# A change to a kernel

A Trainium2 kernel in raw Bass. Each change is traced through the code before it is run; then its result is given, and at the end why.

## The inputs

The reference program's inputs, by name, type and shape:

~~~text
L0_attn_a_x: float32 [2, 1024, 128]
L0_attn_a_w_qkv: float32 [384, 128]
L0_attn_a_w_proj: float32 [128, 128]
L0_attn_a_b_proj: float32 [128]
L0_attn_a_lambda_q1: float32 [4]
L0_attn_a_lambda_k1: float32 [4]
L0_attn_a_lambda_q2: float32 [4]
L0_attn_a_lambda_k2: float32 [4]
L0_attn_a_sub_norm_w: float32 [8]
L0_attn_b_Wq: float32 [128, 128]
L0_attn_b_Wk: float32 [128, 128]
L0_attn_b_Wv: float32 [128, 128]
L0_attn_b_Wo: float32 [128, 128]
L0_attn_b_bo: float32 [128]
L0_ffn_centroids: float32 [64, 128]
L0_ffn_expert_biases: float32 [64]
L0_ffn_Ws_up: float32 [128, 64]
L0_ffn_Ws_down: float32 [64, 128]
L0_ffn_W_up: float32 [64, 128, 64]
L0_ffn_W_down: float32 [64, 64, 128]
~~~

## The kernel

This version passes the check below. Parts that the changes do not touch are left out, as marked.

~~~python
from contextlib import ExitStack
import numpy as np
import concourse.bass as bass
from concourse import mybir
F32 = mybir.dt.float32
F32R = mybir.dt.float32r
BF16 = mybir.dt.bfloat16
ALU = mybir.AluOpType
ACT = mybir.ActivationFunctionType
AX_X = mybir.AxisListType.X
P = 128
BATCH, SEQ, DIM = 2, 1024, 128
NT = BATCH * SEQ // P
TB = SEQ // P
TOK = BATCH * SEQ
BANK = 512
NCH = TOK // BANK
SHIFTS = 4 * BANK // P
LN_EPS = 1e-5
HEADS_A = 16
HD_A = DIM // HEADS_A // 2
SUBS = 2 * HEADS_A
R = 4
GPB = SUBS // R
NG = BATCH * GPB
VD = 2 * HD_A
SCALE_A = HD_A ** -0.5
LAMBDA_INIT = 0.8 - 0.6 * float(np.exp(-0.3 * 0))
EPS_A = 1e-5
Q_SLOTS = (0, 0, 0, 1, 2, 1)
K_SLOTS = (2, 1, 0, 0, 0, 1)
SHIFT_ROW = HD_A * len(Q_SLOTS)
STRIP = 32
STACK_WRITES = 16 * 2 * (len(Q_SLOTS) + 1)
MAX_LOADS = 16 * 2 * R
QPG = 2 * TB
NQ = NG * QPG
LEAD = 12
BODY = 2 * QPG
HEAD_Q = 4
PRING = 4
SCORE_ORDER = (1, 3, 0, 2)
def max_tile(a):
    half, j = a // (2 * TB), a // 2 % TB
    return 2 * (j // 4) + a % 2, 4 * half + j % 4
HEADS_B = 16
HD_B = DIM // HEADS_B
SCALE_B = float(1.0 / np.sqrt(HD_B))
S0 = HEADS_B
S1 = SEQ // S0
E, F, TOPK = 64, 64, 8
PAIRS = E // 2
FULL = PAIRS // 2
WIDES = FULL + 1
LAG = 3
HPLACES = LAG + 1
ZSLOTS = 2
GSLOTS = 3
def max_pass_items():
    index = {}
    for g in range(-LEAD, NQ):
        for key in quad_items(g):
            index[key] = len(index)
    return index
def quad_items(g):
    items = []
    if 0 <= g + LEAD < NQ:
        items.append(("max", g + LEAD, 0))
    if (g + 3) % TB == 0 and 0 <= (g + 3) // TB < 2 * NG:
        items.append(("shift", (g + 3) // TB))
    if 0 <= g + LEAD < NQ:
        items.append(("max", g + LEAD, 1))
    return items
ITEM = max_pass_items()
def output_at(g):
    return (g - 10) // TB if g >= 10 and (g - 10) % TB == 0 and (g - 10) // TB < 2 * NG else None
def score_tiles():
    tiles = {}
    for g in range(NQ + 4):
        for p in range(R):
            if g < NQ:
                tiles["score", g, p] = len(tiles)
            if p == 1 and output_at(g) is not None:
                tiles["out", output_at(g)] = len(tiles)
    return tiles
TILE = score_tiles()
def ring_order(names):
    return {n: i for i, n in enumerate(names)}
A_ITEM = ring_order(["wT"] + [("xT", c) for c in range(NCH)] + [("va", c) for c in range(NCH)] + ["centT"])
D_ITEM = ring_order([("qk", j, c) for c in range(NCH) for j in range(2)])
SIDE = {
    NQ - 12: [("heads_T", 0)], NQ - 11: [("proj", 0), ("stats", ("f", 0))], NQ - 10: [("norm", ("f", 0))],
    NQ - 8: [("x_T", ("f", 0))], NQ - 7: [("affinity", 0)], NQ - 6: [("top", 0)], NQ - 5: [("sum", 0)], NQ - 4: [("gate_T", 0)],
    (0, 1): [("heads_T", 1)], (0, 3): [("proj", 1), ("stats", ("f", 1))], (0, 5): [("norm", ("f", 1))],
    (0, 7): [("x_T", ("f", 1))], (0, 8): [("affinity", 1)], (0, 10): [("top", 1)], (0, 12): [("sum", 1)],
    (0, 14): [("gate_T", 1), ("heads", 1)],
    (1, 2): [("heads_T", 2)], (1, 4): [("proj", 2), ("stats", ("f", 2))], (1, 5): [("y_T", 0), ("stats", ("b", 0))],
    (1, 6): [("norm", ("f", 2))], (1, 7): [("norm", ("b", 0))], (1, 8): [("x_T", ("f", 2))], (1, 9): [("affinity", 2)],
    (1, 10): [("heads_T", 3), ("x_T", ("b", 0))], (1, 11): [("top", 2)], (1, 12): [("proj", 3), ("stats", ("f", 3))],
    (1, 13): [("sum", 2)], (1, 14): [("norm", ("f", 3))], (1, 15): [("gate_T", 2)], (1, 16): [("x_T", ("f", 3))],
    (2, 0): [("affinity", 3)], (2, 2): [("top", 3)], (2, 4): [("sum", 3)], (2, 6): [("gate_T", 3)],
    (4, 1): [("top", 5)], (4, 3): [("sum", 5)], (4, 5): [("gate_T", 5)],
    (6, 1): [("top", 7)], (6, 3): [("sum", 7)], (6, 5): [("gate_T", 7)], (6, 7): [("y_T", 5)],
    (7, 5): [("y_T", 6)],
    (8, 0): [("y_T", 7)],
}
def also(where, *items):
    SIDE[where] = SIDE.get(where, []) + list(items)
for n, b in ((2, 0), (4, 1)):
    c, f = 2 * b + 1, 2 * b + NCH
    also((n, 4), ("y_T", n - 1), ("stats", ("b", c)))
    also((n, 6), ("norm", ("b", c)))
# ... lines 113 to 140 left out
def full_before(g):
    n, w = divmod(g, WIDES)
    return n * FULL + min(w, FULL)
def is_full(g):
    return g % WIDES < FULL
DVE_SIDE = ("proj", "stats", "norm", "y_T", "out_b", "top", "sum")
POOL_SIDE = ("stats", "x_T", "affinity", "top", "sum", "heads")
POOL_BUSY = 6
def works(where, stages):
    return any(st[0] in stages for st in SIDE.get(where, ()))
def low_on_pool(g):
    n, w = divmod(g + 1, WIDES)
    return g >= POOL_BUSY and (works((n, w), DVE_SIDE) and not works((n, w), POOL_SIDE) or not works((n, w), POOL_SIDE) and w % 3 == 0)
def lows_before(g, pool):
    return sum(low_on_pool(k) == pool for k in range(g))
SIDE_STEPS = sorted([k for k in SIDE if isinstance(k, int)]) + sorted([k for k in SIDE if not isinstance(k, int)])
BY_DVE = ("proj", "y_T", "out_b", "gram", "gram_k", "q_k", "energy", "mix_T", "v_mix")
BY_ACT = ("heads_T", "x_T", "affinity", "gate_T", "v_all")
SIDE_ITEMS = [(st, not isinstance(k, int)) for k in SIDE_STEPS for st in SIDE[k] if st[0] in BY_DVE + BY_ACT]
SIDE_ITEM = ring_order([st for st, _ in SIDE_ITEMS])
TAIL_ITEMS = sum(not late for _, late in SIDE_ITEMS)
FREED_DVE = ring_order([st for st, _ in SIDE_ITEMS if st[0] in BY_DVE])
FREED_ACT = ring_order([st for st, _ in SIDE_ITEMS if st[0] in BY_ACT])
SIDE_ORDER = [st for st, _ in SIDE_ITEMS]
LN = ring_order([("a", c) for c in range(NCH)] + [st[1] for k in SIDE_STEPS for st in SIDE[k] if st[0] == "stats"])
def score_banks():
    wide, bank = TILE["score", NQ - LEAD + 1, 0], []
    for n in range(len(TILE)):
        bank.append(4 + n % 3 if n < wide else 3 if n == wide else bank[n - 4])
    before = [max((m for m in range(max(0, n - 8), n) if bank[m] == bank[n]), default=None) for n in range(len(TILE))]
    return bank, before
SCORE_BANK, TILE_BEFORE = score_banks()
TAIL_BANK, SIDE_BANKS = 1, (5, 6, 7)
DOWN_BANK = 4
def side_bank(item):
    n = SIDE_ITEM[item]
    return TAIL_BANK if n < TAIL_ITEMS else SIDE_BANKS[n % 3]
def bank_before(item):
    n = SIDE_ITEM[item]
    return SIDE_ORDER[n - 1] if 0 < n <= TAIL_ITEMS else SIDE_ORDER[n - 3] if n >= TAIL_ITEMS + 3 else None
def chunk_of(key):
    return key[1] % NCH
def hybrid_layer(nc, x, w_qkv, w_proj, b_proj, lam_q1, lam_k1, lam_q2, lam_k2, sub_w,
                 w_q, w_k, w_v, w_o, b_o, cent, e_bias, ws_up, ws_down, w_up, w_down, out):
    ctx = ExitStack()
    with ctx:
        used = {}
        def sb(name, shape, dt=F32, where=ctx):
            used[where] = used.get(where, 0) + int(np.prod(shape[1:])) * (2 if dt == BF16 else 4)
            return where.enter_context(nc.sbuf_tensor(name, shape, dt))
        def sem(name):
            return ctx.enter_context(nc.semaphore(name))
        X = sb("X", [P, NT, DIM])
        XC = sb("XC", [P, NT, DIM])
        SQ = sb("SQ", [P, NT, DIM])
        XT = sb("XT", [P, TOK])
        raw = ExitStack()
        RAWU = sb("RAWU", [P, E * F], where=raw); RAWD = sb("RAWD", [P, PAIRS * DIM], where=raw)
        RAWSU = sb("RAWSU", [P, P], where=raw); RAWSD = sb("RAWSD", [P, DIM], where=raw)
        raw.close()
        WUL = sb("WUL", [P, E * F], F32R); WDL = sb("WDL", [P, PAIRS * DIM], F32R)
        WSUL = sb("WSUL", [P, P], F32R); WSDL = sb("WSDL", [P, DIM], F32R)
        WUH = sb("WUH", [P, E * F], F32R); WDH = sb("WDH", [P, PAIRS * DIM], F32R)
        WSUH = sb("WSUH", [P, P], F32R); WSDH = sb("WSDH", [P, DIM], F32R)
        ident = sb("ident", [P, P]); identb = sb("identb", [P, P], BF16)
        WT = sb("WT", [P, 4, DIM])
        CT = sb("CT", [P, E]); WVT = sb("WVT", [P, DIM])
        T8 = sb("T8", [P, HD_B]); H16 = sb("H16", [P, HEADS_B])
        BLK = sb("BLK", [P, DIM])
        WB = sb("WB", [P, 4, DIM])
        BPROJ = sb("BPROJ", [P, DIM]); BO = sb("BO", [P, DIM]); EBIAS = sb("EBIAS", [P, E])
        SUBW = sb("SUBW", [P, 2, VD])
        LAM = sb("LAM", [P, 4, HD_A]); lam_p = sb("lam_p", [P, 2, HD_A]); lam_s = sb("lam_s", [P, 2])
# ... lines 214 to 216 left out
        POWER = sb("POWER", [P, 1]); MINUS = sb("MINUS", [P, 1])
        top8 = sb("top8", [P, 4, TOPK]); wsum = sb("wsum", [P, 4]); wrec = sb("wrec", [P, 4])
        lam_e = sb("lam_e", [P, 2]); neg_lam = sb("neg_lam", [P, 1])
        VALL = XC[:].rearrange("p t c -> p (t c)").rearrange("p (g t v) -> p g t v", g=NG, t=TB)
        O = XT[:].rearrange("p (g t v) -> p g t v", g=NG, t=TB)
        kept = used[ctx]
        prep = ExitStack()
        PARTS = sb("PARTS", [P, 3, 2, TOK], BF16, where=prep)
        R1 = SQ[:, 0:2 * BANK // DIM, :].rearrange("p t c -> p (t c)").rearrange("p (j n) -> p j n", j=2)
        WQKV = sb("WQKV", [P, 3, DIM], where=prep); WPRJ = sb("WPRJ", [P, DIM], where=prep); CENT = sb("CENT", [E, DIM], where=prep)
        ZEROS = sb("ZEROS", [P, SEQ], BF16, where=prep); ONES = sb("ONES", [P, SEQ], BF16, where=prep)
        prep.close()
        attn = ExitStack()
        PR = sb("PR", [P, PRING, R, BANK], where=attn)
        KB = sb("KB", [P, 2, SEQ], BF16, where=attn)
        QB = sb("QB", [P, 2, SEQ], BF16, where=attn)
        VG = sb("VG", [P, 2, TB, 2, STRIP], where=attn)
        OTS = sb("OTS", [P, 2, BANK], where=attn)
        SHP = sb("SHP", [P, 2, 3 * SHIFTS], BF16, where=attn)
        SHT = sb("SHT", [3 * SHIFTS, 2, P], BF16, where=attn)
        ZERO = sb("ZERO", [P, SHIFTS], where=attn)
        QA = sb("QA", [P, 2, R // 2, SEQ], BF16, where=attn)
        KA = sb("KA", [P, 2, R // 2, BANK], BF16, where=attn)
        NEGMAX = sb("NEGMAX", [P, 2, SHIFTS], where=attn); SHR = sb("SHR", [P, SHIFTS], where=attn)
        OSB = sb("OSB", [P, 2, 4 * R, VD + 1], where=attn)
        ORC = sb("ORC", [P, 4 * R], where=attn); ORT = sb("ORT", [P, 4 * R], where=attn); TM = sb("TM", [P, 4 * R, VD], where=attn)
        attn.close()
        HF = sb("HF", [P, HPLACES, 2, BANK])
        HH = sb("HH", [P, HPLACES, 2, BANK], F32R); HL = sb("HL", [P, HPLACES, 2, BANK], F32R)
        YS = sb("YS", [P, BANK])
        GRAM = sb("GRAM", [P, BATCH, DIM]); GK = sb("GK", [P, BATCH, DIM])
        QK = sb("QK", [P, DIM]); QKR = sb("QKR", [P, HEADS_B])
        EN = sb("EN", [P, HEADS_B]); en_m = sb("en_m", [P, 1]); en_s = sb("en_s", [P, 1]); en_r = sb("en_r", [P, 1])
        MIXT = sb("MIXT", [P, DIM]); MIX = sb("MIX", [P, DIM]); VMIX = sb("VMIX", [P, BATCH, DIM])
        VP = sb("VP", [P, S0, S1]); RT = sb("RT", [P, SEQ])
# ... lines 252 to 254 left out
        XH = sb("XH", [P, TOK], F32R); XL = sb("XL", [P, TOK], F32R)
        CWT = sb("CWT", [E, 2, BANK]); GATE = sb("GATE", [P, GSLOTS, 2, BANK])
        assert used[ctx] <= 207 * 1024, used[ctx]
        CH = SQ[:, TB:TB + 4, 0:E]
        AFF, BI, EX, BR = (SQ[:, j:j + 2, :].rearrange("p t c -> p (t c)").rearrange("p (t e) -> p t e", e=E)
                           for j in (TB + 4, TB + 6, 0, 2))
        PS = ctx.enter_context(nc.psum_tensor("PS", [P, 8, BANK], F32))
        q_stack = nc.dram_tensor("q_stack", (NG, R, STRIP, SEQ), BF16, kind="Internal").ap()
        k_stack = nc.dram_tensor("k_stack", (NG, R, STRIP, SEQ), BF16, kind="Internal").ap()
        gate_d = nc.dram_tensor("gate_d", (2 * NCH, E, BANK), F32, kind="Internal").ap()
        mixed_d = nc.dram_tensor("mixed_d", (BATCH, S0, HD_B, HEADS_B, S1), F32, kind="Internal").ap()
        shift_d = nc.dram_tensor("shift_d", (2, 3, R, BANK), BF16, kind="Internal").ap()
# ... lines 267 to 279 left out
        kb_ld = [sem(f"kb_ld{u}") for u in range(2)]
        m_full, m_free, s_full, p_ready = (sem(n) for n in ("m_full", "m_free", "s_full", "p_ready"))
        av_done, o_evac, o_done, v_cp = (sem(n) for n in ("av_done", "o_evac", "o_done", "v_cp"))
        o_step = sem("o_step")
# ... lines 284 to 300 left out
        def evacuated(item):
            if item in FREED_DVE:
                return side_dve, FREED_DVE[item] + 1
            return side_act, FREED_ACT[item] + 1
        block = ctx.enter_context(nc.Block())
        @block.sync
        def _(sp):
# ... lines 308 to 317 left out
            def fill_shift_rows(b):
                for stack, fill in ((q_stack, ZEROS), (k_stack, ONES)):
                    rows = stack[b * GPB:(b + 1) * GPB, :, SHIFT_ROW:STRIP, :].rearrange("g r s n -> (g r) (s n)")
                    sp.dma_start(rows, fill[:].unsqueeze(1).to_broadcast([P, 2, SEQ])).then_inc(st_w[b], 16)
            def write_parts(b, part):
                for j, (stack, slots) in enumerate(((q_stack, Q_SLOTS), (k_stack, K_SLOTS))):
                    src = PARTS[:, part, j, b * SEQ:(b + 1) * SEQ]
                    places = [c for c, a in enumerate(slots) if a == part]
                    for c in places:
                        rows = stack[b * GPB:(b + 1) * GPB, :, HD_A * c:HD_A * (c + 1), :].rearrange("g r d n -> (g r) d n")
                        sp.dma_start(rows, src).then_inc(st_w[b], 16)
            def write_stacks(b):
                n = 2 * (NCH // BATCH) * (b + 1)
                for part, made in enumerate((qk_hi, qk_mid, qk_lo)):
                    sp.wait_ge(made, n)
                    write_parts(b, part)
# ... lines 334 to 342 left out
            def load_strips(stack, tile, u, g, there):
                sp.dma_start(tile[:, u, :], stack[g].rearrange("r s n -> (r s) n")).then_inc(there, 16)
            def load_max(u, g, keys=True):
                for rp in range(R // 2):
                    for h in range(2):
                        strips = slice(2 * STRIP * h, 2 * STRIP * (h + 1))
                        sp.dma_start(QA[strips, u, rp, :],
                                     q_stack[g, 2 * rp:2 * rp + 2].rearrange("r s n -> (r s) n")).then_inc(qa_ld[u], 16)
                        if not keys:
                            continue
                        sp.dma_start(KA[strips, u, rp, :],
                                     k_stack[g, 2 * rp:2 * rp + 2, :, h * BANK:(h + 1) * BANK].rearrange("r s n -> (r s) n")
                                     ).then_inc(qa_ld[u], 16)
# ... lines 356 to 365 left out
            def shift_rows(s, half):
                u, hs = s % 2, 2 * s + half
                sp.wait_ge(m_free, ITEM["shift", hs] + 1)
                sp.dma_start(shift_d[half].rearrange("a r (t n) -> (a r t) n", n=P), SHT[:, half, :]).then_inc(sh_w, 16)
                sp.wait_ge(sh_w, 48 * s + 16 * (half + 2))
                for r in range(R):
                    lo = STRIP * r + SHIFT_ROW
                    sp.dma_start(QB[lo:lo + 3, u, half * BANK:(half + 1) * BANK], shift_d[half, :, r, :]).then_inc(sh_r, 16)
            def group_loads(s, more):
                u = s % 2
                if s >= 2:
                    sp.wait_ge(s_full, TILE["score", QPG * (s - 1) - 1, R - 1] + 1)
                if s:
                    load_strips(q_stack, QB, u, s, sh_w)
                    load_strips(k_stack, KB, u, s, kb_ld[u])
                for half in range(2):
                    shift_rows(s, half)
                if more:
                    sp.wait_ge(m_full, ITEM["max", QPG * s + QPG - 1, 1] + 1)
                    load_max(u, s + 2)
            for s in range(NG):
                group_loads(s, s < NG - 2)
            rows_out = out.rearrange("b (n p) c -> p (b n) c", p=P)
            def mix_out(b):
                sp.wait_ge(*evacuated(("v_all", 2 * b + 1)))
                sp.dma_start(mixed_d[b].rearrange("i d a j -> (d a) i j"), VP[:]).then_inc(mix_w[b], 16)
            def mix_back(b):
                sp.wait_ge(mix_w[b], 16)
                if b:
                    sp.wait_ge(*evacuated(("out_b", 1)))
                sp.dma_start(RT[:], mixed_d[b].rearrange("i d a j -> (i d) (a j)")).then_inc(mix_r[b], 16)
            def store(c):
                sp.wait_ge(*evacuated(("y_T", NCH + c)))
                sp.dma_start(rows_out[:, 4 * c:4 * c + 4, :], X[:, 4 * c:4 * c + 4, :]).then_inc(stored, 16)
            def write_gates(n):
                sp.wait_ge(*evacuated(("gate_T", n)))
                sp.dma_start(gate_d[n], CWT[:, n % 2, :]).then_inc(gate_w, 16)
            write_gates(0)
            for n in range(2 * NCH):
                sp.wait_ge(gate_w, 16 * (n + 1))
                gates = gate_d[n].rearrange("(w u h) t -> w h u t", u=2, h=2)
                for w in range(FULL):
# ... lines 408 to 415 left out
                    if (n, w) in ((3, 3), (5, 3)):
                        mix_back((n - 3) // 2)
                    if n > NCH and w == 9:
                        store(n - NCH - 1)
                if n < 2 * NCH - 1:
# ... lines 421 to 424 left out
        def _(pool):
            nsteps = [0]
            def link(ins):
                nsteps[0] += 1
                ins.then_inc(pool_step, 1)
                pool.wait_ge(pool_step, nsteps[0])
# ... lines 431 to 441 left out
            def newton(r, t, v, done):
                link(nc.gpsimd.tensor_tensor(t, r, r, op=ALU.mult))
                link(nc.gpsimd.tensor_tensor(t, t, v, op=ALU.mult))
                link(nc.gpsimd.tensor_scalar(t, t, -0.5, 1.5, ALU.mult, ALU.add))
                nc.gpsimd.tensor_tensor(r, r, t, op=ALU.mult).then_inc(done, 1)
            def root_inverse(r, t, v, done):
                link(nc.gpsimd.tensor_tensor(r, v, POWER[:].to_broadcast(list(v.shape)), op=ALU.pow))
                newton(r, t, v, done)
            def root_of(key):
                n = LN[key]
                pool.wait_ge(ln_var, n + 1)
                root_inverse(ln_inv[:, n % 2, :], ln_tmp[:, n % 2, :], ln_ve[:, n % 2, :], ln_r_ok)
            for c in range(NCH):
                root_of(("a", c))
            def low_weights(n, dst, src, hi):
                pool.wait_ge(w_hi, n + 1)
                nc.gpsimd.tensor_tensor(dst[:], src[:], hi[:].bitcast(F32), op=ALU.subtract).then_inc(w_lo, 1)
            def values(u, g):
                pool.wait_ge(a_free, A_ITEM["va", NCH - 1] + 1)
                nc.gpsimd.tensor_copy(
                    VG[:, u, :, :, 0:VD],
                    VALL[:, bass.ds(g, 1), :, :].rearrange("p o t (h d) -> p (o t) h d", d=VD)).then_inc(v_cp, 1)
            def shift_parts(hs):
                pool.wait_ge(m_free, ITEM["max", TB * hs + TB - 1, 1] + 1)
                u, w = hs % 2, SHIFTS
                nc.gpsimd.tensor_tensor(SHP[:, u, 0:w], NEGMAX[:, u, :], ZERO[:], op=ALU.add).then_inc(sh_split, 1)
                pool.wait_ge(sh_split, (4 * hs + 1))
                nc.gpsimd.tensor_tensor(SHR[:], NEGMAX[:, u, :], SHP[:, u, 0:w], op=ALU.subtract).then_inc(sh_split, 1)
                pool.wait_ge(sh_split, (4 * hs + 2))
                nc.gpsimd.tensor_tensor(SHP[:, u, w:2 * w], SHR[:], ZERO[:], op=ALU.add).then_inc(sh_split, 1)
                pool.wait_ge(sh_split, (4 * hs + 3))
                nc.gpsimd.tensor_tensor(SHP[:, u, 2 * w:3 * w], SHR[:], SHP[:, u, w:2 * w], op=ALU.subtract).then_inc(sh_split, 1)
                pool.wait_ge(sh_split, (4 * hs + 4))
# ... lines 475 to 525 left out
            def heads(b):
                pool.wait_ge(v_cp, NG)
                nc.gpsimd.tensor_tensor(
                    XC[:, b * TB:(b + 1) * TB, :].rearrange("p t (g v) -> p t g v", v=2 * VD),
                    O[:, b * GPB:(b + 1) * GPB, :, :].rearrange("p g t v -> p t g v"),
                    SUBW[:].rearrange("p j v -> p (j v)").unsqueeze(1).unsqueeze(1).to_broadcast([P, TB, GPB, 2 * VD]),
                    op=ALU.mult).then_inc(heads_ok, 1)
            for hs in range(1, 2 * NG):
                shift_parts(hs)
                if hs >= 2:
                    output(hs - 2)
                if hs % 2 == 0 and hs < 2 * NG - 2:
                    pool.wait_ge(av_done, TB * hs)
                    values((hs // 2 + 1) % 2, hs // 2 + 1)
                if 2 <= hs < 2 * NG - 1:
                    heads_norm(hs - 2)
                if hs == 2 * NG - 3:
                    heads(0)
            def side(where):
                for stage, arg in SIDE.get(where, ()):
                    if stage == "heads":
                        heads(arg)
                    elif stage == "x_T" and arg[0] == "f":
                        cols = slice(chunk_of(arg) * BANK, (chunk_of(arg) + 1) * BANK)
                        pool.wait_ge(xh_ok, arg[1] + 1)
# ... lines 551 to 567 left out
            def low(g):
                pool.wait_ge(hh_ok, g + 1)
                if g >= HPLACES:
                    pool.wait_ge(down_ok, g - HPLACES + 1)
                k, u = g % HPLACES, 2 if is_full(g) else 1
                nc.gpsimd.tensor_tensor(HL[:, k, 0:u, :], HF[:, k, 0:u, :], HH[:, k, 0:u, :].bitcast(F32),
                                        op=ALU.subtract).then_inc(hl_pool, 1)
            for where in range(NQ - BODY + HEAD_Q, NQ):
                side(where)
                if where == NQ - 11:
                    heads_norm(2 * NG - 3)
            for k in (2 * NG - 2, 2 * NG - 1):
                output(k)
                heads_norm(k)
            for g in range(2 * NCH * WIDES):
                n, w = divmod(g, WIDES)
                side((n, w))
                if g and low_on_pool(g - 1):
                    low(g - 1)
            if low_on_pool(2 * NCH * WIDES - 1):
                low(2 * NCH * WIDES - 1)
        @block.scalar
        def _(act):
            def evac(key, dst, src):
                n = A_ITEM[key]
                act.wait_ge(a_full, n + 1)
                nc.scalar.activation(dst, src(n % 4), ACT.Copy).then_inc(a_free, 1)
# ... lines 595 to 597 left out
            def load_up(part):
                es = slice(part * E // 4, (part + 1) * E // 4)
                act.dma_start(RAWU[:].rearrange("d (e f) -> d e f", f=F)[:, es, :],
                              w_up[es, :, :].rearrange("e d f -> d e f")).then_inc(ld_up, 16)
            def high_and_middle(c):
                cols = slice(c * BANK, (c + 1) * BANK)
                for j in range(2):
                    n = D_ITEM["qk", j, c]
                    act.wait_ge(d_full, n + 1)
                    nc.scalar.activation(PARTS[:, 0, j, cols], PS[:, 4 + n % 4, :], ACT.Copy).then_inc(qk_hi, 1)
                for j in range(2):
                    n = D_ITEM["qk", j, c]
                    act.wait_ge(qk_r1, n + 1)
                    nc.scalar.activation(PARTS[:, 1, j, cols], R1[:, n % 2, :], ACT.Copy).then_inc(qk_mid, 1)
# ... lines 612 to 625 left out
            for rp in range(R // 2):
                for h in range(2):
                    act.dma_start(KA[2 * STRIP * h:2 * STRIP * (h + 1), 0, rp, :],
                                  k_stack[0, 2 * rp:2 * rp + 2, :, h * BANK:(h + 1) * BANK].rearrange("r s n -> (r s) n")
                                  ).then_inc(qa_ld[0], 16)
# ... lines 631 to 642 left out
            def exp_quad(s):
                if s >= PRING:
                    act.wait_ge(av_done, s - (PRING - 1))
                for p, r in enumerate(SCORE_ORDER):
                    n = TILE["score", s, p]
                    act.wait_ge(s_full, n + 1)
                    nc.scalar.activation(PR[:, s % PRING, r, :], PS[:, SCORE_BANK[n], :], ACT.Exp, scale=SCALE_A).then_inc(p_ready, 1)
                    if p == 0 and s >= 9 and (s - 9) % TB == 0:
                        evac_out(s)
                    if p == 1 and output_at(s) is not None:
                        copy_out(output_at(s))
            def evac_out(s):
                k = (s - 9) // TB
                act.wait_ge(av_done, s - 1)
                if k >= 2:
                    act.wait_ge(s_full, TILE["out", k - 2] + 1)
                nc.scalar.activation(OTS[:, k % 2, :], PS[:, 7, :], ACT.Copy).then_inc(o_evac, 1)
            def copy_out(k):
                n = TILE["out", k]
                act.wait_ge(s_full, n + 1)
                if k >= 2:
                    act.wait_ge(o_done, k - 1)
                nc.scalar.activation(OSB[:, k % 2, :, :], PS[:, SCORE_BANK[n], :].rearrange("p (m v) -> p m v", v=STRIP)[:, :, 0:VD + 1],
                                     ACT.Copy).then_inc(p_ready, 1)
            def side_evac(item, dst, src, func=ACT.Copy):
                act.wait_ge(side_full, SIDE_ITEM[item] + 1)
                nc.scalar.activation(dst, src, func).then_inc(side_act, 1)
            def side(where):
                for item in SIDE.get(where, ()):
                    stage, arg = item
                    bank = side_bank(item) if item in SIDE_ITEM else None
                    if stage == "heads_T":
                        side_evac(item, XT[:, arg * BANK:(arg + 1) * BANK], PS[:, bank, :])
                    elif stage == "x_T":
# ... lines 677 to 680 left out
                        if arg[0] == "b":
                            nc.scalar.activation(XT[:, cols], PS[:, bank, :], ACT.Copy).then_inc(side_act, 1)
                        else:
                            nc.scalar.activation(XT[:, cols], PS[:, bank, :], ACT.Copy)
                            nc.scalar.activation(XH[:, cols], PS[:, bank, :], ACT.Copy).then_inc(xh_ok, 1)
                            act.wait_ge(xh_ok, arg[1] + 1)
                            act.sem_inc(side_act, 1)
                    elif stage == "affinity":
                        side_evac(item, AFF, PS[:, bank, 0:4 * E].rearrange("p (t e) -> p t e", e=E))
                        act.wait_ge(*evacuated(item))
                        if isinstance(where, int):
                            nc.scalar.activation(EX, AFF, ACT.Exp, scale=-1.0).then_inc(ex_ok, 1)
                        else:
                            nc.scalar.activation(EX, AFF, ACT.Sigmoid).then_inc(ex_ok, 1)
                    elif stage == "gate_T":
# ... lines 696 to 707 left out
            def high(g):
                if g >= HPLACES:
                    act.wait_ge(down_ok, g - HPLACES + 1)
                if is_full(g):
                    act.wait_ge(hf_ok, full_before(g) + 1)
                else:
                    act.wait_ge(silu_ok, g + 1)
                k, u = g % HPLACES, 2 if is_full(g) else 1
                nc.scalar.activation(HH[:, k, 0:u, :], HF[:, k, 0:u, :], ACT.Copy).then_inc(hh_ok, 1)
            def silu(g):
                act.wait_ge(z_full, g + 1)
                z = 2 * (g % ZSLOTS)
                if is_full(g):
                    nc.scalar.activation(PS[:, z:z + 2, :], PS[:, z:z + 2, :], ACT.Silu).then_inc(silu_ok, 1)
                    return
                if g >= HPLACES:
                    act.wait_ge(hh_ok, g - HPLACES + 1)
                    act.wait_ge(hl_ok, lows_before(g - HPLACES + 1, False))
                    act.wait_ge(hl_pool, lows_before(g - HPLACES + 1, True))
                nc.scalar.activation(HF[:, g % HPLACES, 0, :], PS[:, z, :], ACT.Silu).then_inc(silu_ok, 1)
            def chunk_sum(n):
                act.wait_ge(down_ok, (n + 1) * WIDES)
                nc.scalar.activation(YS[:], PS[:, DOWN_BANK, :], ACT.Copy).then_inc(y_evac, 1)
            for s in range(NQ):
                exp_quad(s)
                side(s)
            silu(0)
            evac_out(NQ + 1)
            silu(1)
            copy_out(2 * NG - 1)
            for g in range(2 * NCH * WIDES):
                n, w = divmod(g, WIDES)
                if n and w == LAG:
                    chunk_sum(n - 1)
                side((n, w))
# ... lines 743 to 750 left out
        def _(dve):
            nsteps = [0]
            def link(ins):
                nsteps[0] += 1
                ins.then_inc(dve_step, 1)
                dve.wait_ge(dve_step, nsteps[0])
            def stats(key):
                n, c = LN[key], chunk_of(key)
                for t in range(4):
                    last = nc.vector.bn_stats(ln_st[:, n % 2, t, :], X[:, 4 * c + t, :])
                link(last)
                for t in range(4):
                    last = nc.vector.bn_aggr(ln_mv[:, n % 2, t, :], ln_st[:, n % 2, t, :])
                link(last)
                nc.vector.tensor_scalar(ln_ve[:, n % 2, :], ln_mv[:, n % 2, :, 1], LN_EPS, None, ALU.add).then_inc(ln_var, 1)
            def norm(key):
                n, c = LN[key], chunk_of(key)
                dve.wait_ge(ln_r_ok, n + 1)
                for t in range(4):
                    last = nc.vector.tensor_scalar(XC[:, 4 * c + t, :], X[:, 4 * c + t, :], ln_mv[:, n % 2, t, 0:1],
                                                   ln_inv[:, n % 2, t:t + 1], ALU.subtract, ALU.mult)
                last.then_inc(ln_xn, 1)
            def rest_and_low(c):
                cols = slice(c * BANK, (c + 1) * BANK)
                for j in range(2):
                    n = D_ITEM["qk", j, c]
                    dve.wait_ge(qk_hi, n + 1)
                    nc.vector.tensor_tensor(R1[:, n % 2, :], PS[:, 4 + n % 4, :], PARTS[:, 0, j, cols], op=ALU.subtract).then_inc(qk_r1, 1)
                for j in range(2):
                    n = D_ITEM["qk", j, c]
                    dve.wait_ge(qk_r1, n + 1)
                    dve.wait_ge(qk_mid, n + 1)
                    nc.vector.tensor_tensor(PARTS[:, 2, j, cols], R1[:, n % 2, :], PARTS[:, 1, j, cols], op=ALU.subtract).then_inc(qk_lo, 1)
                dve.wait_ge(qk_lo, 2 * (c + 1))
# ... lines 785 to 800 left out
            nc.vector.tensor_copy(BLK[:].rearrange("p (a d) -> p a d", d=HD_B),
                                  H16[:].unsqueeze(2).to_broadcast([P, HEADS_B, HD_B])).then_inc(blk_ok, 1)
            def slot(it):
                return 2 * (it % 2)
            def max_quad(s):
                for key in quad_items(s):
                    it = ITEM[key]
                    e = slot(it)
                    dve.wait_ge(m_full, it + 1)
                    if key[0] == "max":
                        ga, a = key[1] // QPG, 2 * (key[1] % QPG) + key[2]
                        hs = 2 * ga + a // (2 * TB)
                        if a % (2 * TB) == 0 and hs >= 2:
                            dve.wait_ge(sh_split, 4 * (hs - 1))
                        r, nt = max_tile(a)
                        col = 4 * r + nt % 4
                        nc.vector.tensor_reduce(NEGMAX[:, hs % 2, col:col + 1], PS[:, e:e + 2, :].rearrange("p b n -> p (b n)"),
                                                axis=AX_X, op=ALU.max, negate=True).then_inc(m_free, 1)
                    else:
                        hs = key[1]
                        if hs >= 2:
                            dve.wait_ge(sh_w, 48 * (hs // 2 - 1) + 16 * (hs % 2 + 2))
                        nc.vector.tensor_copy(SHT[:, hs % 2, :], PS[0:3 * SHIFTS, e, 0:P // 2].bitcast(BF16)).then_inc(m_free, 1)
            for s in range(-LEAD, NQ - BODY + HEAD_Q):
                max_quad(s)
            def gated(g):
                h, k, z = full_before(g), g % HPLACES, 2 * (g % ZSLOTS)
                dve.wait_ge(silu_ok, g + 1)
                dve.wait_ge(gate_ld[h % GSLOTS], 32 * (h // GSLOTS + 1))
                if g >= HPLACES:
                    dve.wait_ge(hh_ok, g - HPLACES + 1)
                    dve.wait_ge(hl_ok, lows_before(g - HPLACES + 1, False))
                    dve.wait_ge(hl_pool, lows_before(g - HPLACES + 1, True))
                nc.vector.tensor_tensor(HF[:, k, :, :], PS[:, z:z + 2, :], GATE[:, h % GSLOTS, :, :], op=ALU.mult).then_inc(hf_ok, 1)
            def low(g):
                if g >= HPLACES:
                    dve.wait_ge(down_ok, g - HPLACES + 1)
                dve.wait_ge(hh_ok, g + 1)
                k, u = g % HPLACES, 2 if is_full(g) else 1
                nc.vector.tensor_tensor(HL[:, k, 0:u, :], HF[:, k, 0:u, :], HH[:, k, 0:u, :].bitcast(F32),
                                        op=ALU.subtract).then_inc(hl_ok, 1)
            def side(where):
                for item in SIDE.get(where, ()):
                    stage, arg = item
                    bank = side_bank(item) if item in SIDE_ITEM else None
                    if item in FREED_DVE:
                        dve.wait_ge(side_full, SIDE_ITEM[item] + 1)
                    if stage in ("proj", "out_b"):
                        tiles = X[:, 4 * arg:4 * arg + 4, :].rearrange("p t c -> p (t c)")
                        if stage == "proj":
                            dve.wait_ge(xb_ok, 1)
                        else:
                            dve.wait_ge(x_biased, arg + 1)
                        nc.vector.tensor_tensor(tiles, tiles, PS[:, bank, :], op=ALU.add).then_inc(side_dve, 1)
# ... lines 855 to 857 left out
                    elif stage == "stats":
                        c = chunk_of(arg)
                        before = {"f": ("proj", c) if arg[1] < NCH else ("out_b", c), "b": ("y_T", c)}[arg[0]]
                        dve.wait_ge(*evacuated(before))
                        stats(arg)
# ... lines 863 to 906 left out
                    elif stage == "v_mix":
                        nc.vector.tensor_copy(VMIX[:, arg, :].rearrange("p (d a) -> p a d", a=HEADS_B),
                                              PS[:, bank, 0:DIM].rearrange("p (a d) -> p a d", d=HD_B)).then_inc(side_dve, 1)
            for s in range(NQ - BODY + HEAD_Q, NQ):
                max_quad(s)
                side(s)
            for g in range(2 * NCH * WIDES):
                n, w = divmod(g, WIDES)
                side((n, w))
                if is_full(g):
                    gated(g)
                if g and not low_on_pool(g - 1):
                    low(g - 1)
            if not low_on_pool(2 * NCH * WIDES - 1):
                low(2 * NCH * WIDES - 1)
            side((2 * NCH, 0))
        @block.tensor
        def _(pe):
            mm = nc.tensor.matmul
            def ring(key, items, full, free, put):
                n = items[key]
                if n >= 4:
                    pe.wait_ge(free, n - 3)
                put((0 if items is A_ITEM else 4) + n % 4).then_inc(full, 1)
            def transposes(tiles):
                def put(n):
                    for j, t in enumerate(tiles):
                        last = nc.tensor.transpose(PS[:, n, j * P:j * P + t.shape[0]], t, ident[0:t.shape[0], 0:t.shape[0]])
                    return last
                return put
            pe.wait_ge(ident_ok, 1)
            pe.wait_ge(ld_w, 32)
            ring("wT", A_ITEM, a_full, a_free, transposes([WQKV[:, j, :] for j in range(3)] + [WPRJ[:]]))
            def chunk(w, c):
                return lambda n: mm(PS[:, n, :], w, XT[:, c * BANK:(c + 1) * BANK], start=True, stop=True)
            def tokens(src, w, c):
                def put(n):
                    for j in range(4):
                        t = 4 * c + j
                        last = mm(PS[:, n, j * P:(j + 1) * P], src[:, t * P:(t + 1) * P], w, start=True, stop=True)
                    return last
                return put
            def queries_and_keys(c):
                pe.wait_ge(a_free, A_ITEM["xT", c] + 1)
                for j in range(2):
                    ring(("qk", j, c), D_ITEM, d_full, qk_r1, chunk(WT[:, j, :], c))
            for c in range(NCH):
                pe.wait_ge(ln_xn, LN["a", c] + 1)
                ring(("xT", c), A_ITEM, a_full, a_free, transposes([XC[:, 4 * c + j, :] for j in range(4)]))
                if c:
                    queries_and_keys(c - 1)
            queries_and_keys(NCH - 1)
            for c in range(NCH):
                ring(("va", c), A_ITEM, a_full, a_free, tokens(XT, WT[:, 2, :], c))
            def centroids(n):
                nc.tensor.transpose(PS[:, n, 0:E], CENT[:], ident[0:E, 0:E])
                return nc.tensor.transpose(PS[:, n, E:E + DIM], WB[:, 2, :], ident[:])
            pe.wait_ge(ld_b, 16 * 5)
            ring("centT", A_ITEM, a_full, a_free, centroids)
            pe.wait_ge(qk_r1, 2 * NCH)
            pe.wait_ge(a_free, A_ITEM["centT"] + 1)
            pe.wait_ge(identb_ok, 1)
            def m_items(which):
                for key in which:
                    it = ITEM[key]
                    e = 2 * (it % 2)
                    if it >= 2:
                        pe.wait_ge(m_free, it - 1)
                    if key[0] == "max":
                        ga, a = key[1] // QPG, 2 * (key[1] % QPG) + key[2]
                        (r, nt), u = max_tile(a), ga % 2
                        if a == 0:
                            pe.wait_ge(qa_ld[u], MAX_LOADS * (ga // 2 + 1))
                        for h in range(2):
                            lo = 2 * STRIP * h + STRIP * (r % 2)
                            last = mm(PS[:, e + h, :], QA[lo:lo + STRIP, u, r // 2, nt * P:(nt + 1) * P],
                                      KA[lo:lo + STRIP, u, r // 2, :], start=True, stop=True)
                    else:
                        hs = key[1]
                        pe.wait_ge(sh_split, 4 * (hs + 1))
                        last = nc.tensor.transpose(PS[0:3 * SHIFTS, e, 0:P // 2].bitcast(BF16), SHP[:, hs % 2, :], identb[:])
                    last.then_inc(m_full, 1)
            def bank_free(n):
                before = TILE_BEFORE[n]
                if before is not None:
                    pe.wait_ge(p_ready, before + 1)
                elif SCORE_BANK[n] == 3:
                    pe.wait_ge(m_free, ITEM["max", NQ - 1, 1] + 1)
            def scores(s, p):
                n, q = TILE["score", s, p], s % QPG
                half, mt, u = q // TB, q % TB, s // QPG % 2
                if q == 0 and p == 0:
                    grp = s // QPG
                    pe.wait_ge(kb_ld[u], 16 * (grp // 2 + 1))
                if q % TB == 0 and p == 0:
                    pe.wait_ge(sh_r, 64 * (s // TB + 1))
                bank_free(n)
                r = SCORE_ORDER[p]
                strip = slice(STRIP * r, STRIP * (r + 1))
                mm(PS[:, SCORE_BANK[n], :], KB[strip, u, mt * P:(mt + 1) * P],
                   QB[strip, u, half * BANK:(half + 1) * BANK], start=True, stop=True).then_inc(s_full, 1)
            def out_tile(k):
                n = TILE["out", k]
                bank_free(n)
                pe.wait_ge(o_evac, k + 1)
                for j in range(4):
                    last = nc.tensor.transpose(PS[:, SCORE_BANK[n], j * P:(j + 1) * P], OTS[:, k % 2, j * P:(j + 1) * P], ident[:])
                last.then_inc(s_full, 1)
            def weighted_values(s, h):
                q = s % QPG
                mt, u = q % TB, s // QPG % 2
                if mt == 0 and h == 0:
                    return
                if h == 0 or mt == 0:
                    pe.wait_ge(p_ready, TILE["score", s, R - 1] + 1)
                if q == 0:
                    pe.wait_ge(v_cp, s // QPG + 1)
                if mt == 0 and s:
                    pe.wait_ge(o_evac, s // TB)
                cols = slice(h * BANK // 2, (h + 1) * BANK // 2) if mt else slice(0, BANK)
                for r in range(R):
                    last = mm(PS[STRIP * r:STRIP * (r + 1), 7, cols], VG[:, u, mt, r // 2, :], PR[:, s % PRING, r, cols],
                              start=mt == 0, stop=mt == TB - 1 and h == 1)
                if h:
                    last.then_inc(av_done, 1)
            def quad(s):
                items = quad_items(s)
                scored, valued = s >= 0, s >= 1
                if scored:
                    scores(s, 0)
                m_items(items[:1])
                if scored:
                    scores(s, 1)
                if output_at(s) is not None:
                    out_tile(output_at(s))
                if valued:
                    weighted_values(s - 1, 0)
                if scored:
                    scores(s, 2)
                m_items(items[1:2])
                if scored:
                    scores(s, 3)
                if s >= NQ - BODY + HEAD_Q:
                    side(s)
                if valued:
                    weighted_values(s - 1, 1)
                m_items(items[2:])
            def side(where):
                for item in SIDE.get(where, ()):
                    stage, arg = item
                    bank = side_bank(item) if item in SIDE_ITEM else None
                    if item not in SIDE_ITEM:
                        continue
                    before = bank_before(item)
                    if before is not None:
                        pe.wait_ge(*evacuated(before))
                    elif SIDE_ITEM[item] == 0:
                        pe.wait_ge(m_free, ITEM["max", NQ - 1, 1] + 1)
                    if stage == "heads_T":
                        pe.wait_ge(heads_ok, arg // 2 + 1)
                        last = transposes([XC[:, 4 * arg + j, :] for j in range(4)])(bank)
                    elif stage == "proj":
                        pe.wait_ge(*evacuated(("heads_T", arg)))
                        last = tokens(XT, WT[:, 3, :], arg)(bank)
                    elif stage == "x_T":
                        c = chunk_of(arg)
                        pe.wait_ge(ln_xn, LN[arg] + 1)
                        last = transposes([XC[:, 4 * c + j, :] for j in range(4)])(bank)
                    elif stage == "affinity":
                        pe.wait_ge(*evacuated(("x_T", ("f", arg))))
                        for j in range(4):
                            t = 4 * (arg % NCH) + j
                            last = mm(PS[:, bank, j * E:(j + 1) * E], XT[:, t * P:(t + 1) * P], CT[:], start=True, stop=True)
                    elif stage == "gate_T":
                        pe.wait_ge(ch_ok, arg + 1)
                        for j in range(4):
                            last = nc.tensor.transpose(PS[0:E, bank, j * P:(j + 1) * P], CH[:, j, :], ident[:])
                    elif stage == "y_T":
                        pe.wait_ge(y_evac, arg + 1)
                        last = transposes([YS[:, j * P:(j + 1) * P] for j in range(4)])(bank)
                    elif stage == "gram":
                        for j in range(TB):
                            t = XC[:, arg * TB + j, :]
                            last = mm(PS[:, bank, 0:DIM], t, t, start=j == 0, stop=j == TB - 1)
                    elif stage == "gram_k":
                        pe.wait_ge(*evacuated(("gram", arg)))
                        last = mm(PS[:, bank, 0:DIM], GRAM[:, arg, :], WB[:, 1, :], start=True, stop=True)
                    elif stage == "q_k":
                        pe.wait_ge(*evacuated(("gram_k", arg)))
                        last = mm(PS[:, bank, 0:DIM], WB[:, 0, :], GK[:, arg, :], start=True, stop=True)
                    elif stage == "energy":
                        pe.wait_ge(blk_ok, 1)
                        pe.wait_ge(*evacuated(("q_k", arg)))
                        last = mm(PS[:, bank, 0:HEADS_B], BLK[:], QKR[:], start=True, stop=True)
                    elif stage == "mix_T":
                        pe.wait_ge(mix_in, arg + 1)
                        last = nc.tensor.transpose(PS[:, bank, 0:DIM], MIXT[:], ident[:])
                    elif stage == "v_mix":
                        pe.wait_ge(*evacuated(("mix_T", arg)))
                        last = mm(PS[:, bank, 0:DIM], WVT[:], MIX[:], start=True, stop=True)
                    elif stage == "v_all":
                        pe.wait_ge(*evacuated(("v_mix", arg // 2)))
                        pe.wait_ge(*evacuated(("x_T", ("b", arg))))
                        last = chunk(VMIX[:, arg // 2, :], arg)(bank)
                    elif stage == "out_b":
                        pe.wait_ge(mix_r[arg // 2], 16)
                        last = tokens(RT, WB[:, 3, :], arg % 2)(bank)
                    last.then_inc(side_full, 1)
            def split3(dst, ah, al, bh, bl, first, last):
                mm(dst, ah, bh, start=first, stop=False)
                mm(dst, ah, bl, start=False, stop=False)
                return mm(dst, al, bh, start=False, stop=last)
            def up(g):
                n, w = divmod(g, WIDES)
                cols = slice(n % NCH * BANK, (n % NCH + 1) * BANK)
                if g >= ZSLOTS:
                    before = g - ZSLOTS
                    if is_full(before):
                        pe.wait_ge(hf_ok, full_before(before) + 1)
                    else:
                        pe.wait_ge(silu_ok, before + 1)
                for u in range(2 if w < FULL else 1):
                    j = 2 * w + u
                    wh, wl = (WUH[:, j * P:(j + 1) * P], WUL[:, j * P:(j + 1) * P]) if w < FULL else (WSUH[:], WSUL[:])
                    last = split3(PS[:, 2 * (g % ZSLOTS) + u, :], wh, wl, XH[:, cols], XL[:, cols], True, True)
                last.then_inc(z_full, 1)
            def down(g):
                n, w = divmod(g, WIDES)
                k = g % HPLACES
                if w == 0 and n:
                    pe.wait_ge(y_evac, n)
                pe.wait_ge(hh_ok, g + 1)
                if low_on_pool(g):
                    pe.wait_ge(hl_pool, lows_before(g + 1, True))
                else:
                    pe.wait_ge(hl_ok, lows_before(g + 1, False))
                for u in range(2 if w < FULL else 1):
                    j = 2 * w + u
                    wh, wl = (WDH[:, j * DIM:(j + 1) * DIM], WDL[:, j * DIM:(j + 1) * DIM]) if w < FULL else (WSDH[:], WSDL[:])
                    last = split3(PS[:, DOWN_BANK, :], wh, wl, HH[:, k, u, :], HL[:, k, u, :], j == 0, w == FULL)
                last.then_inc(down_ok, 1)
            for s in range(-LEAD, NQ):
                quad(s)
            pe.wait_ge(w_lo, 4)
# ... lines 1151 to 1153 left out
            for h in range(2):
                weighted_values(NQ - 1, h)
            up(1)
            out_tile(2 * NG - 1)
            for g in range(2 * NCH * WIDES):
                n, w = divmod(g, WIDES)
                if g == 1:
                    pe.wait_ge(p_ready, len(TILE))
                side((n, w))
                if w == 0 and n:
                    pe.wait_ge(xl_ok, n + 1)
                if g > 1:
# ... lines 1166 to 1171 left out
_INS = ["L0_attn_a_x", "L0_attn_a_w_qkv", "L0_attn_a_w_proj", "L0_attn_a_b_proj", "L0_attn_a_lambda_q1",
# ... lines 1173 to 1175 left out
_OUTS = [((BATCH, SEQ, DIM), "float32")]
def kernel(**inputs):
# ... lines 1178 to 1183 left out
    for name in _INS:
        a = _np.ascontiguousarray(inputs[name])
        arrays[f"in_{name}_dram"] = a
        args.append(nc.dram_tensor(f"in_{name}_dram", a.shape, _mybir.dt.from_np(a.dtype), kind="ExternalInput").ap())
    for i, (shape, dtype) in enumerate(_OUTS):
        dt = _mybir.dt.from_np(_np.dtype(dtype))
        args.append(nc.dram_tensor(f"out_{i}_dram", shape, dt, kind="ExternalOutput").ap())
    hybrid_layer(nc, *args)
    r = _run(nc, [arrays], core_ids=[0])
    return r.results[0]["out_0_dram"]
~~~

## The check

Each version is built for the chip and then run in the instruction-level simulator with its race detector on. The run must end, and the outputs must be finite and agree with the reference within bounds. A version can fail by a data race, a semaphore race, a deadlock, NaN or inf, wrong values, a read of memory that it has not written, or a refusal by the build. The simulator fills memory that was never written with NaN and refuses most reads of bytes that still belong to an earlier tile.

## Change 1, to the kernel above

~~~diff
--- before.py
+++ after.py
@@ -39,6 +39,7 @@
 BODY = 2 * QPG
 HEAD_Q = 4
 PRING = 4
+HEAD_TWICE = 6
 SCORE_ORDER = (1, 3, 0, 2)
 def max_tile(a):
     half, j = a // (2 * TB), a // 2 % TB
@@ -977,10 +978,11 @@
                         (r, nt), u = max_tile(a), ga % 2
                         if a == 0:
                             pe.wait_ge(qa_ld[u], MAX_LOADS * (ga // 2 + 1))
-                        for h in range(2):
-                            lo = 2 * STRIP * h + STRIP * (r % 2)
-                            last = mm(PS[:, e + h, :], QA[lo:lo + STRIP, u, r // 2, nt * P:(nt + 1) * P],
-                                      KA[lo:lo + STRIP, u, r // 2, :], start=True, stop=True)
+                        for _ in range(2 if HEAD_TWICE <= it < 2 * LEAD + 2 else 1):
+                            for h in range(2):
+                                lo = 2 * STRIP * h + STRIP * (r % 2)
+                                last = mm(PS[:, e + h, :], QA[lo:lo + STRIP, u, r // 2, nt * P:(nt + 1) * P],
+                                          KA[lo:lo + STRIP, u, r // 2, :], start=True, stop=True)
                     else:
                         hs = key[1]
                         pe.wait_ge(sh_split, 4 * (hs + 1))
@@ -1029,12 +1031,22 @@
                               start=mt == 0, stop=mt == TB - 1 and h == 1)
                 if h:
                     last.then_inc(av_done, 1)
+            def keep_busy(s, parity):
+                if s < NQ - LEAD + 2:
+                    return
+                if s == NQ - LEAD + 2 and not parity:
+                    pe.wait_ge(m_free, len(ITEM))
+                for h in range(2):
+                    lo = 2 * STRIP * h + STRIP * parity
+                    mm(PS[:, 2 * h, :], QA[lo:lo + STRIP, (NG - 1) % 2, 0, 0:P], KA[lo:lo + STRIP, (NG - 1) % 2, 0, :],
+                       start=True, stop=True)
             def quad(s):
                 items = quad_items(s)
                 scored, valued = s >= 0, s >= 1
                 if scored:
                     scores(s, 0)
                 m_items(items[:1])
+                keep_busy(s, 0)
                 if scored:
                     scores(s, 1)
                 if output_at(s) is not None:
@@ -1044,6 +1056,7 @@
                 if scored:
                     scores(s, 2)
                 m_items(items[1:2])
+                keep_busy(s, 1)
                 if scored:
                     scores(s, 3)
                 if s >= NQ - BODY + HEAD_Q:
~~~

### Trace

1. The diff, hunk by hunk.
- Hunk 1 adds the constant `HEAD_TWICE = 6`.
- Hunk 2, in `m_items`, issues the matmul pair of a "max" item twice when `6 <= it < 26`. It touches banks `e`, `e + 1`, `QA`, `KA`, and `m_full` through `last`.
- Hunk 3 adds `keep_busy`: two matmuls into banks `2 * h` = 0 and 2 from `QA`/`KA` slot 1, one wait on `m_free`, no increment.
- Hunks 3 and 4 call `keep_busy(s, 0)` after `m_items(items[:1])` and `keep_busy(s, 1)` after `m_items(items[1:2])`.

2. Constants. `HD_A` = 4, `SUBS` = 32, `GPB` = 8, `NG` = 16, `TB` = 8, `QPG` = 16, `NQ` = 256, `LEAD` = 12, `STRIP` = 32. `keep_busy` returns for `s < 246` and runs for s = 246 to 255.

3. Hunk 2, which items repeat. For g = -12 to -4, `quad_items` gives two max items each: indices 0 to 17. At g = -3, `(g + 3) % TB == 0` gives 18 (max), 19 (shift 0), 20 (max). Then g = -2 gives 21, 22; g = -1 gives 23, 24; g = 0 gives 25, 26. Max items 6 to 18 and 20 to 25 repeat; the shift branch is untouched.

4. Does the repeat change values or counts? Each matmul has `start=True, stop=True` and covers a whole bank, so the second overwrites with the same product. `last` is the final matmul and `last.then_inc(m_full, 1)` stays outside the loop: one increment per item. The Trainium skill, "TensorE: Matmul & The Clock Gate", states that matmuls start and complete in program order, so `dve.wait_ge(m_full, it + 1)` covers all four. The wait `pe.wait_ge(m_free, it - 1)` still precedes the first.

5. Does the repeat put two row tiles on one bank? For h = 0, `lo = 32 * (r % 2)`, bank `e`; for h = 1, `lo = 64 + 32 * (r % 2)`, bank `e + 1`. Each bank is written twice from the same row tile. Item 25 sits between `scores(0, 0)` and `scores(0, 1)`, which write banks 4 and 5. No bank is shared.

6. Hunk 3, the wait. Max items exist while `g + 12 < 256`, so g ≤ 243. Shift items need `(g + 3) // 8 < 32`; the last is hs = 31 at g = 245. `len(ITEM)` = 512 + 32 = 544. `max_quad` increments `m_free` once per item, so 544 is the final value. Index 543 is the shift: `e` = 2, transpose issued in `quad(245)` after `sh_split` ≥ 128. The vector copy to `SHT` waits for `m_full` ≥ 544 and `sh_w` ≥ 48·14 + 48 = 720, written by `shift_rows(14, 1)`. `max_quad(245)` follows `side(244)` on the vector engine, and ("heads_T", 0) is not a vector stage. Nothing needs PE work of `quad(246)`, so no cycle forms, and every max and shift read of banks 0 to 3 precedes the first `keep_busy` matmul.

7. Operands. `QA[lo:lo + 32, 1, 0, 0:128]` and `KA[lo:lo + 32, 1, 0, :]` are bf16 in SBUF, K = 32, N = 512, one fp32 bank out. Slot 1 holds group 15, loaded by `load_max(1, 15)` at s = 13 and awaited by `pe.wait_ge(qa_ld[u], MAX_LOADS * (ga // 2 + 1))` with ga = 15. `more` is false for s ≥ 14, so no later load lands there.

8. Do `QA`/`KA` bytes get a new owner? After `attn.close()`, `HF`, `HH`, `HL`, `YS` and later tensors can reuse that space. Per-partition offsets in declaration order: `PR` 0 to 32768, `KB` and `QB` to 40960, `VG` to 45056, `OTS` to 49152, `SHP` 192, `SHT` 512, `ZERO` 64, so `QA` spans about 49920 to 58112 and `KA` to 62208. New side: `HF`, `HH`, `HL` 16384 each to 49152, `YS` to 51200, `GRAM`, `GK` to 53248, `QK`, `QKR`, `EN`, scalars, `MIXT`, `MIX`, `VMIX` to about 55950, `VP` to about 60050, `RT` to about 64140. These are written in the expert phase: `YS` after `down_ok`, the others after `side_full` or `mix_w`, all behind later PE instructions. `XH` begins beyond 64140, past `KA`, so the write of `XH` at s = 248 misses both. Lines 252 to 254 are left out; their tensors also lie past `RT`.

9. Banks 0 and 2 against the scores. `score_banks`: tiles before `wide = TILE["score", 245, 0]` use 4, 5, 6; tile `wide` uses 3; later tiles repeat `bank[n - 4]`, so banks 3 to 6. `weighted_values` uses bank 7. None meets 0 or 2.

10. Banks 0 and 2 against the side items. Keys 244 to 252 are integer keys, so these are tail items, and `side_bank` gives `TAIL_BANK` = 1. Their scalar and vector reads of bank 1 run beside PE writes to banks 0 and 2. The Trainium skill, "PSUM — Partial Sum Buffer", states that different banks run clean and that a start flag clears bits only in the bank written. No accumulation group is open in 0 or 2.

11. Row tiles among the new matmuls. Parity 0 writes bank 0 from rows 0 to 31 and bank 2 from rows 64 to 95. Parity 1 writes bank 0 from rows 32 to 63 and bank 2 from rows 96 to 127. The same PSUM page warns that two row tiles writing one bank at the same time collide. Question: what separates them? After `keep_busy(s, 0)` comes `scores(s, 1)` on rows 96 to 127, then `weighted_values(s - 1, 0)` behind `p_ready`, with K = 128 matmuls, then `scores(s, 2)` on rows 0 to 31. That last one uses the row tile of the parity-0 write to bank 0, and `scores(s, 3)` on rows 64 to 95 comes only after parity 1.

12. The bank 2 case at mt = 0. For s = 249, `weighted_values(248, 0)` returns early, `output_at(249)` is None, and `quad_items(249)` is empty. The order is bank 0 (rows 0), bank 2 (rows 64), score (rows 96), score (rows 0), bank 0 (rows 32), bank 2 (rows 96). The score on rows 0 reuses the rows of the first bank 0 write, and the second bank 2 write reuses the rows of `scores(249, 1)`, which starts after the first bank 2 write. Each score also passes `bank_free`, a `p_ready` wait paced by full 512-column `Exp` activations. With in-order start and end, the same-bank writes are separated by an intervening matmul on a repeated row tile, but no semaphore on the earlier write orders them.

13. Parity 1 to the next parity 0: `weighted_values(s - 1, 1)` always issues four K = 128 matmuls over all rows between them.

14. After the loop. `up(1)` writes banks 2 and 3 with `start` set; `silu(0)` reads bank 0 after `z_full`, incremented by a later matmul, which completes after the last `keep_busy` write. The issue of `up(0)` lies in lines 1151 to 1153, left out. K = 128 matmuls of `weighted_values(254, 1)` follow `keep_busy(255, 1)`. The filler results feed nothing.

15. Weighing. No count, value or wait cycle changes. The riskiest new access is the filler write to bank 2 against the last shift copy, closed by `pe.wait_ge(m_free, len(ITEM))`. The possible remaining fault is the same-bank writes from alternating row tiles in steps 11 and 12, separated only by PE order; a report there would be a bank conflict. The version is expected to pass.

Verdict before the run: it passes the check (chance of passing: 73 in 100).

### Result

The version failed with a data race.

~~~text
PsumBankConflict: PSUM bank conflict (core 0): PE WRITE(PS) and the earlier PE WRITE(PS) both use PSUM bank 0, partitions 0-31, and nothing orders them: the earlier instruction is PE instruction #4090 and engine PE is only synchronized with PE instructions through #4080. PSUM collision: two Tensor Engine matmuls from different row tiles (stationary operands at SBUF partitions 0 and 32, tiling mode 32x128) write the same PSUM bank quadrant (partitions 0-127 and 0-127) without ordering. The PE array runs different row tiles of one tiling mode concurrently; on trn2 this is NRT error 1004 (PSUM_COLLISION) at 4 or more fp32 columns per matmul and silently wrong sums at 1-2 columns.
Prior Instruction I-15129 :  PE Matmult wait:S[m_free]>=544 out=[dt.float32@PS_set:[[4096, 128], [1, 512]]] in=[dt.bfloat16@KA_set+1024:[[2048, 32], [1, 512]], dt.bfloat16@QA_set+2048:[[4096, 32], [1, 128]]] start_tensor_calc=True stop_tensor_calc=True tile_size=(32, 128) tile_position=(0, 0) 
Current Instruction I-15140 :  PE Matmult out=[dt.float32@PS_set:[[4096, 128], [1, 512]]] in=[dt.bfloat16@KA_set+66560:[[2048, 32], [1, 512]], dt.bfloat16@QA_set+133120:[[4096, 32], [1, 128]]] start_tensor_calc=True stop_tensor_calc=True tile_size=(32, 128) tile_position=(32, 0) 
~~~

## Trying a fix

Steps 11 and 12 found this fault. I-15129 is `keep_busy(246, 0)` with h = 0, stationary at partition 0; I-15140 is `keep_busy(246, 1)` at partition 32. Both write bank 0. Making `lo` independent of `parity` repairs banks 0 and 2 without borrowing a used bank.

~~~diff
--- before.py
+++ after.py
@@ -1038,5 +1038,5 @@
                     pe.wait_ge(m_free, len(ITEM))
                 for h in range(2):
-                    lo = 2 * STRIP * h + STRIP * parity
+                    lo = 2 * STRIP * h
                     mm(PS[:, 2 * h, :], QA[lo:lo + STRIP, (NG - 1) % 2, 0, 0:P], KA[lo:lo + STRIP, (NG - 1) % 2, 0, :],
                        start=True, stop=True)
~~~

Every filler matmul into bank 0 now uses rows 0 to 31, and every one into bank 2 rows 64 to 95, so queue order suffices. The `m_free` wait still separates them from the earlier max items. Slot 1 holds loaded data in both strips, and no count or space total changes. The remaining risk is a hidden conflict with the left-out `up(0)` lines or a reused operand byte; both look unlikely. Chance of passing: 90 in 100.

The patched version passed the check.

The run confirms that taking `parity` out of `lo` closes the fault; it was not run on a chip. This is a cure: each filler bank keeps one row tile, and both calls remain. It gives up only the alternation of rows. The feared conflict with `up(0)`, a guess at left-out lines, did not show. No other printed place needs mending. Neither the bank 2 half nor the doubled max items was tested alone.

## Why change 1 failed

The rule is in the message and in the Trainium skill, "PSUM — Partial Sum Buffer": different row tiles must not write one bank at once, and software must synchronize them. Before the change, max items 18 and 20 wrote bank 0 from rows 0, then 32, protected by `pe.wait_ge(m_free, it - 1)`. On a chip an overlap would raise status 1004; whether the fillers overlap there is unclear.

The trace in hindsight. Step 11 found the alternating row tiles and cited the collision rule; step 12 admitted "no semaphore on the earlier write orders them". Step 15 called them "separated only by PE order" and still forecast a pass. The unchecked assumption, made in step 12, was that in-order start and end, or an intervening matmul on a repeated row tile, keeps the two writes apart. The cited rule asks for software synchronization. The code showed its absence: `keep_busy` increments nothing, and no wait between the two calls covers an instruction issued after the first filler.

Step 12 examined s = 249 rather than the first trip, s = 246. There `weighted_values(245, 0)` issues four K = 128 matmuls between the fillers, and the checker still objects, so step 13's close does not satisfy it either. Step 15 also named the wrong riskiest access. The bank 2 alternation (rows 64, then 96) is likely the same fault; the patched version lacks it.

To carry over. When matmuls of one tiling mode write the same PSUM bank and 32-partition quadrant from different row tiles, look for a semaphore wait whose chain covers the earlier write's completion or an explicit drain between them, or keep such writes on one row tile or in different banks; for the checker, PE program order and intervening matmuls do not count, even when the results are never read.
